# A change to a kernel

A Trainium2 kernel in Tile. Each change is traced through the code before it is run; then its result is given, and at the end why.

## The kernel

This version passes the check below. Parts that the changes do not touch are left out, as marked.

~~~python
# ... lines 1 to 3 stand in the diff
import concourse.tile as tile
from concourse import mybir
from concourse._compat import with_exitstack
from concourse.masks import make_identity
F32 = mybir.dt.float32
F32R = mybir.dt.float32r
AF = mybir.ActivationFunctionType
ALU = mybir.AluOpType
AX = mybir.AxisListType
PSUM = bass.MemoryType.PSUM
DRAM = bass.MemoryType.DRAM
P = 128
T = 512
GROUP = 8
HEADS = 8
D = 32
QUAD = 4
KG = HEADS * D // P
EPS = 1e-5
def group_norm_scales(nc, small, psum, tag, stats, gmat, eps_t):
    out = []
    for k in range(stats.shape[1]):
        mv = small.tile([P, 2], F32, name="gn_mv")
        nc.vector.bn_aggr(mv, stats[:, k, :, :].rearrange("p a s -> p (a s)"))
        ps = psum.tile([P, T], F32, name="gn_mean_ps", tag=tag)
        nc.tensor.matmul(ps[:, 0:1], lhsT=gmat, rhs=mv[:, 0:1], start=True, stop=True)
        sc = small.tile([P, 2], F32, name="gn_sc", bufs=4)
        nc.vector.tensor_copy(sc[:, 0:1], ps[:, 0:1])
        d = small.tile([P, 1], F32, name="gn_d")
        nc.vector.tensor_sub(d, mv[:, 0:1], sc[:, 0:1])
        e = small.tile([P, 1], F32, name="gn_e")
        nc.vector.scalar_tensor_tensor(e, d, d, mv[:, 1:2], ALU.mult, ALU.add)
        ps2 = psum.tile([P, T], F32, name="gn_var_ps", tag=tag)
        nc.tensor.matmul(ps2[:, 0:1], lhsT=gmat, rhs=e, start=True, stop=True)
        sd = small.tile([P, 1], F32, name="gn_sd")
        nc.scalar.activation(sd, ps2[:, 0:1], AF.Sqrt, bias=eps_t)
        nc.vector.reciprocal(sc[:, 1:2], sd)
        out.append(sc)
    return out
class Slots:
    def __init__(self):
        self.now = 0
        self.waiting = []
    def start(self, slot, gen):
        self.waiting.append([slot, gen])
    def run(self):
        for entry in list(self.waiting):
            if entry[0] <= self.now:
                try:
                    entry[0] = self.now + (next(entry[1]) or 1)
# ... lines 54 to 64 stand in the diff
    KD = DI // P
    R = w["W_dtT"].shape[0]
    NP = w["W_xpT"].shape[1]
    N = (NP - R) // 2
    HID = w["W1T"].shape[1]
# ... lines 70 to 91 stand in the diff
        return t
    def load_vec(name, src, k):
        t = wp.tile([P, k], F32, name=name)
        nc.sync.dma_start(t, src.rearrange("(k p) -> p k", p=P))
        return t
    gamma = load_vec("gamma", w["gamma"], KC)
    beta = load_vec("beta", w["beta"], KC)
    w_in = load_rows("w_in", w["W_inT"], KC)
    conv_w = wp.tile([P, KD, TAPS], F32, name="conv_w")
    nc.sync.dma_start(conv_w, w["conv_w"].rearrange("(k p) o t -> p k (o t)", p=P))
    conv_b = load_vec("conv_b", w["conv_b"], KD)
    w_xp = load_rows("w_xp", w["W_xpT"], KD)
    b_dt = load_vec("b_dt", w["b_dt"], KD)
# ... lines 105 to 111 stand in the diff
    b_1 = load_vec("b_1", w["b1"], KH)
    w_2 = load_rows("w_2", w["W2T"], KH)
    b_2 = load_vec("b_2", w["b2"], KC)
# ... lines 115 to 453 stand in the diff
        self.v = pool.tile([groups, P, L // P, P], F32, name="v_dram")
        self.x = pool.tile([groups, P, L], F32, name="x_dram")
    def image(self, b):
        return self.x[b * KG : (b + 1) * KG].rearrange("g c t -> (g c) t")
def load_stack(nc, dst, src, which):
    src = src.rearrange("s c h t -> s c (h t)")
    dst = dst.rearrange("p h t -> p (h t)").bitcast(F32)
    for i in range(2):
        if which:
            nc.sync.dma_start(dst[2 * i * D : 2 * (i + 1) * D, :], src.rearrange("s c x -> (s c) x"))
        else:
            for j in range(2):
                nc.sync.dma_start(dst[(2 * i + j) * D : (2 * i + j + 1) * D, :], src[i])
@with_exitstack
def attention_block(ctx, tc, b, stats, consts, w, out, scratch, range_t):
    nc = tc.nc
    ident, gmat, _, eps_t = consts
    C, L = out.shape
    KC = C // P
    NT = L // T
# ... lines 474 to 476 left out
    wp = ctx.enter_context(tc.tile_pool(name=f"l1w{b}", bufs=1))
    ps_s = ctx.enter_context(tc.tile_pool(name=f"l1pss{b}", bufs=2, space=PSUM))
    ps_a = ctx.enter_context(tc.tile_pool(name=f"l1psa{b}", bufs=1, space=PSUM))
    ps_2 = ctx.enter_context(tc.tile_pool(name=f"l1ps2{b}", bufs=1, space=PSUM))
    ps_o = ctx.enter_context(tc.tile_pool(name=f"l1pso{b}", bufs=1, space=PSUM))
# ... lines 482 to 486 left out
    p1 = ctx.enter_context(tc.tile_pool(name=f"l1p1{b}", bufs=1))
    p2 = ctx.enter_context(tc.tile_pool(name=f"l1p2{b}", bufs=2))
    kp = ctx.enter_context(tc.tile_pool(name=f"l1k{b}", bufs=NT + 1))
    ep = ctx.enter_context(tc.tile_pool(name=f"l1e{b}", bufs=6))
    keys = {}
# ... lines 492 to 503 left out
        with tc.tile_pool(name=f"l1p{b}", bufs=2) as pp:
# ... lines 505 to 528 left out
                halves = pp.tile([P, 2, KC, T], F32R, name="halves")
# ... lines 530 to 573 left out
    tiles = {}
# ... lines 575 to 601 left out
    def values(s):
        i, c = divmod(s, NC)
        g = i // NT
        if c == 0:
            tiles[i].po = ps_o.tile([P, T], F32, name="po")
        for h in range(4):
            nc.tensor.matmul(
                tiles[i].po[h * D : (h + 1) * D, :],
                lhsT=v[:, c, g * P + h * D : g * P + (h + 1) * D],
                rhs=todo[s].e[h // 2][:, h % 2, :],
                start=(c == 0),
                stop=(c == NC - 1),
            )
        del todo[s]
# ... lines 616 to 620 left out
            tile_.acc = ps_a.tile([P, 2, T], F32, name="acc")
# ... lines 622 to 625 left out
        acc, acc_p = tile_.acc, tile_.acc_p
# ... lines 627 to 642 left out
        acc = p1.tile([P, 3, T], F32, name="acc_sb")
        nc.vector.tensor_copy(acc[:, 0:2, :], d.acc)
        nc.vector.tensor_add(acc[:, 2, :], d.acc_2, d.acc_p[:, 0, :])
        po = p1.tile([P, T], F32, name="po_sb")
# ... lines 647 to 650 left out
        ps = ps_2.tile([P, T], F32, name="sums_ps", tag="a2")
# ... lines 652 to 657 left out
        nc.scalar.activation(res, res, AF.Identity, bias=b_qkv[:, 2 * KC + g : 2 * KC + g + 1])
        yield
        at = b * KG * NT + i
# ... lines 661 to 671 left out
    with tc.manual_schedule():
        logits(0)
        s = 0
        while s <= S or side.waiting:
# ... lines 676 to 698 left out
    ps = ctx.enter_context(tc.tile_pool(name="range_ps", bufs=1, space=PSUM))
# ... lines 700 to 714 left out
def attention_any_range(ctx, tc, consts, w, out, scratch):
    nc = tc.nc
    ident = consts[0]
    groups, _, L = scratch.x.shape
    B, C, _ = out.shape
    NT = L // T
# ... lines 721 to 723 left out
    p1 = ctx.enter_context(tc.tile_pool(name="g1", bufs=1))
    p2 = ctx.enter_context(tc.tile_pool(name="g2", bufs=2))
    ps = ctx.enter_context(tc.tile_pool(name="gps", bufs=2, space=PSUM))
# ... lines 727 to 731 left out
    with tc.For_i(0, groups, 1) as g:
# ... lines 733 to 737 left out
        bias = p1.tile([P, 1], F32, name="g_bias")
        nc.vector.tensor_copy(bias, bv.rearrange("p b g -> p (b g)")[:, bass.ds(g, 1)])
        with tc.For_i(0, NT, 1) as t:
# ... lines 741 to 745 left out
            for h in range(4):
# ... lines 747 to 764 left out
                po = ps.tile([2 * D, T], F32, name="g_po", bufs=1)
# ... lines 766 to 773 left out
                r = p2.tile([D, T], F32, name="g_r")
                nc.vector.reciprocal(r, po[D : 2 * D, :])
                nc.vector.tensor_mul(o[h * D : (h + 1) * D, :], po[0:D, :], r)
            nc.vector.scalar_tensor_tensor(o, o, bias, x, ALU.add, ALU.add)
            nc.sync.dma_start(out[bass.ds(g, 1), :, bass.ds(t * T, T)].rearrange("o c t -> (o c) t"), o)
@with_exitstack
def conv_preact_kernel(ctx: ExitStack, tc: tile.TileContext, x: bass.AP, w: dict, out: bass.AP):
    nc = tc.nc
    B, C, L = x.shape
    KC = C // P
    NT = L // T
    const = ctx.enter_context(tc.tile_pool(name="const", bufs=1))
    ident = const.tile([P, P], F32, name="ident")
    make_identity(nc, ident)
    gmat = const.tile([P, P], F32, name="gmat")
    nc.sync.dma_start(gmat, w["group_mean"])
    lnmat = const.tile([P, P], F32, name="lnmat")
    nc.vector.memset(lnmat, 1.0 / C)
    eps_t = const.tile([P, 1], F32, name="eps_t")
    nc.vector.memset(eps_t, EPS)
# ... lines 794 to 810 stand in the diff
def kernel(**inputs):
    import concourse.bacc as bacc
    import numpy as np
    from concourse.bass_utils import run_bass_kernel_spmd
    given = {n: np.asarray(a) for n, a in inputs.items()}
    B, C, H, W = given["x"].shape
    arrays = {"x": given["x"].reshape(B, C, H * W)}
    for name in ("gamma", "beta", "conv_w", "conv_b", "b_dt", "D", "b1", "b2"):
        arrays[name] = given[f"L0_conv_{name}"]
    for name in ("W_in", "W_xp", "W_dt", "W_out", "W1", "W2"):
        arrays[f"{name}T"] = given[f"L0_conv_{name}"].T
    arrays["qkv_wT"] = given["L1_conv_qkv_w"].T
    arrays["qkv_b"] = given["L1_conv_qkv_b"]
    qkv = np.arange(3 * C).reshape(3 * KG, 4, D)
    qkv[: 2 * KG] = qkv[: 2 * KG].transpose(0, 2, 1).reshape(2 * KG, 4, D)
    for name in ("qkv_wT", "qkv_b"):
        arrays[name] = arrays[name][..., qkv.reshape(-1)]
    arrays["group_mean"] = np.kron(np.eye(P // GROUP), np.ones((GROUP, GROUP))).astype(np.float32) / GROUP
    A_log = given["L0_conv_A_log"]
    R, (DI, N) = given["L0_conv_W_dt"].shape[1], A_log.shape
    arrays["A_log"] = A_log.reshape(-1, P // QUAD, QUAD, N // QUAD, QUAD).transpose(1, 4, 0, 2, 3).reshape(P, -1)
    arrays["sum4"] = np.kron(np.eye(P // QUAD), np.ones((QUAD, 1))).astype(np.float32)
    order = np.arange(P).reshape(P // QUAD, QUAD).T.reshape(-1)
# ... lines 834 to 837 left out
    pick = np.zeros((64 + R + 2 * N, N // QUAD, P // QUAD, QUAD), np.float32)
# ... lines 839 to 852 left out
~~~

## The check

Each version is built for the chip and then run in the instruction-level simulator with its race detector on. The run must end, and the outputs must be finite and agree with the reference within bounds. A version can fail by a data race, a semaphore race, a deadlock, NaN or inf, wrong values, a read of memory that it has not written, or a refusal by the build. The simulator fills memory that was never written with NaN and refuses most reads of bytes that still belong to an earlier tile. Tile gives a tile its slot at its first write; tiles of one tag take their slots in the order in which the code first writes them, while other ready work may be reordered; a deadlock over slots is found when the kernel is built.

## Change 1, to the kernel above

~~~diff
--- before.py
+++ after.py
@@ -1,3 +1,5 @@
+import heapq
+import itertools
 import math
 from contextlib import ExitStack
 import concourse.bass as bass
@@ -54,11 +56,148 @@
                 except StopIteration:
                     self.waiting.remove(entry)
         self.now += 1
+class Ring:
+    def __init__(self, pool, shape, name, bufs, dtype=F32, free=False):
+        self.make = lambda: pool.tile(shape, dtype, name=name, tag=name, bufs=bufs)
+        self.bufs, self.free = bufs, free
+        self.asked = 0
+        self.given = []
+class Buf:
+    def __init__(self, ring=None, parts=1, tile=None):
+        self.ring, self.parts, self.tile = ring, parts, tile
+        self.left, self.free, self.given = 0, 0.0, False
+    def __getitem__(self, part):
+        return (self, part)
+class Plan:
+    HANDOVER = 0.2
+    TABLE = 1.3
+    TABLES = {"exp": "natural_log_exp_and_others", "gelu": "gelu_and_others", "silu": "silu_and_others"}
+    class Task:
+        pass
+    def __init__(self, nc):
+        self.nc = nc
+        self.tasks = []
+        self.writer, self.readers = {}, {}
+    @staticmethod
+    def keys(items):
+        for item in items:
+            if isinstance(item, Buf):
+                for part in range(item.parts):
+                    yield item, part
+            else:
+                yield item
+    def add(self, engine, due, cost, emit, reads=(), writes=(), tables=(), lands=0.0):
+        task = Plan.Task()
+        task.engine, task.due, task.cost, task.emit = engine, due, cost, emit
+        task.tables, task.lands, task.at = tables, lands, len(self.tasks)
+        deps = set()
+        reads, writes = list(self.keys(reads)), list(self.keys(writes))
+        for key in reads:
+            deps.add(self.writer.get(key))
+        for key in writes:
+            deps.add(self.writer.get(key))
+            deps.update(self.readers.get(key, ()))
+        for key in reads:
+            self.readers.setdefault(key, []).append(task)
+        for key in writes:
+            self.writer[key], self.readers[key] = task, []
+        deps -= {None, task}
+        task.deps, task.behind = len(deps), []
+        task.ready, task.start = 0.0, None
+        for dep in deps:
+            dep.behind.append(task)
+        task.bufs = list({id(b): b for b, _ in reads + writes}.values())
+        for buf in task.bufs:
+            if buf.ring and not buf.left:
+                buf.turn = buf.ring.asked
+                buf.ring.asked += 1
+            buf.left += 1
+        self.tasks.append(task)
+    def room(self, task, now):
+        for buf in task.bufs:
+            ring = buf.ring
+            if not ring or buf.given:
+                continue
+            if not ring.free and len(ring.given) < buf.turn:
+                return False
+            if len(ring.given) >= ring.bufs:
+                old = ring.given[-ring.bufs]
+                if old.left or old.free > now:
+                    return False
+        return True
+    def order(self):
+        waiting = {}
+        for task in self.tasks:
+            waiting.setdefault(task.engine, [])
+            if not task.deps:
+                waiting[task.engine].append(task)
+        free = dict.fromkeys(waiting, 0.0)
+        times, now = [0.0], 0.0
+        table = None
+        out = []
+        dues = sorted(self.tasks, key=lambda task: task.due)
+        oldest = 0
+        while len(out) < len(self.tasks):
+            now = heapq.heappop(times)
+            while times and times[0] <= now:
+                heapq.heappop(times)
+            for engine, tasks in waiting.items():
+                if free[engine] > now:
+                    continue
+                while dues[oldest].start is not None and oldest + 1 < len(dues):
+                    oldest += 1
+                best = None
+                for task in tasks:
+                    if task.ready <= now and task.due <= dues[oldest].due + HORIZON:
+                        rank = (task.due + (SWITCH if task.tables and table not in task.tables else 0), task.at)
+                        if (best is None or rank < best[0]) and self.room(task, now):
+                            best = rank, task
+                if best is None:
+                    continue
+                task = best[1]
+                tasks.remove(task)
+                out.append(task)
+                task.table = None
+                end = now + task.cost
+                if task.tables and table not in task.tables:
+                    table = task.table = task.tables[0]
+                    end += self.TABLE
+                task.start = now
+                free[engine] = end
+                done = end + task.lands
+                heapq.heappush(times, end)
+                heapq.heappush(times, now)
+                task.new = [buf for buf in task.bufs if buf.ring and not buf.given]
+                for buf in task.new:
+                    buf.ring.given.append(buf)
+                    buf.given = True
+                for buf in task.bufs:
+                    buf.left -= 1
+                    buf.free = max(buf.free, done + self.HANDOVER)
+                    if not buf.left:
+                        heapq.heappush(times, buf.free)
+                for other in task.behind:
+                    other.deps -= 1
+                    other.ready = max(other.ready, done + (0 if other.engine == engine else self.HANDOVER))
+                    if not other.deps:
+                        waiting[other.engine].append(other)
+                        heapq.heappush(times, other.ready)
+        return out
+    def issue(self):
+        for task in self.order():
+            if task.table:
+                self.nc.scalar.preload_act_table_set(self.TABLES[task.table])
+            for buf in task.new:
+                buf.tile = buf.ring.make()
+            task.emit()
+SWITCH = 6
+HORIZON = 24
 @with_exitstack
-def mamba_block(ctx, tc, b, x, stats_in, stats_out, consts, w, out):
+def mamba_stage(ctx, tc, xs, stats_out, consts, w, outs):
     nc = tc.nc
     ident, gmat, lnmat, eps_t = consts
-    C, L = x.shape
+    IMAGES = len(xs)
+    C, L = xs[0].shape
     KC = C // P
     NT = L // T
     DI = w["conv_w"].shape[0]
@@ -70,22 +209,47 @@
     KH = HID // P
     TAPS = w["conv_w"].shape[2]
     HALO = TAPS - 1
-    PAIRS = KD // 2
     NQ = N // QUAD
+    PQ = P // QUAD
     LOW = 64
     NS = LOW + NP
-    wp = ctx.enter_context(tc.tile_pool(name=f"l0w{b}", bufs=1))
-    p1 = ctx.enter_context(tc.tile_pool(name=f"l0p1{b}", bufs=1))
-    p2 = ctx.enter_context(tc.tile_pool(name=f"l0p2{b}", bufs=2))
-    p3 = ctx.enter_context(tc.tile_pool(name=f"l0p3{b}", bufs=3))
-    rowp = ctx.enter_context(tc.tile_pool(name=f"l0r{b}", bufs=NQ))
-    drp = ctx.enter_context(tc.tile_pool(name=f"l0dr{b}", bufs=2, space=DRAM))
-    ps_y = ctx.enter_context(tc.tile_pool(name=f"l0psy{b}", bufs=1, space=PSUM))
-    ps_d = ctx.enter_context(tc.tile_pool(name=f"l0psd{b}", bufs=1, space=PSUM))
-    ps_a = ctx.enter_context(tc.tile_pool(name=f"l0psa{b}", bufs=2, space=PSUM))
-    ps_bn = ctx.enter_context(tc.tile_pool(name=f"l0psbn{b}", bufs=1, space=PSUM))
-    ps_f = ctx.enter_context(tc.tile_pool(name=f"l0psf{b}", bufs=2, space=PSUM))
-    ps_b = ctx.enter_context(tc.tile_pool(name=f"l0psb{b}", bufs=1, space=PSUM))
+    wp = ctx.enter_context(tc.tile_pool(name="l0w", bufs=1))
+    sb = ctx.enter_context(tc.tile_pool(name="l0s", bufs=2))
+    dr = ctx.enter_context(tc.tile_pool(name="l0d", bufs=2, space=DRAM))
+    ps = ctx.enter_context(tc.tile_pool(name="l0ps", bufs=2, space=PSUM))
+    def ring(name, bufs, n=1, pool=None, rows=P, dtype=F32, free=False):
+        return Ring(pool or sb, [rows, T] if n == 1 else [rows, n, T], name, bufs, dtype, free)
+    mm = ring("mm", 3, pool=ps, free=True)
+    r_yn, r_u, r_z = ring("yn", 3, KC), ring("u", KD + 1), ring("z", KD)
+    r_xm = Ring(sb, [P, HALO + T], "xm", 3)
+    r_tmp = ring("tmp", 3, free=True)
+    r_lw, r_dt = ring("lw", 2), ring("dt", 2)
+    r_dtr, r_dtur = ring("dt_rep", 4, 2), ring("dtu_rep", 4, 2)
+    r_b, r_c = ring("b", NQ), ring("c", NQ)
+    r_da0, r_da1 = ring("da0", 3), ring("da1", 2, pool=ps)
+    r_bn, r_dbu1 = ring("bn", 2, pool=ps), ring("dbu1", 3)
+    r_h, r_y = ring("h", 5, 2), ring("y", 1, pool=ps)
+    r_proj, r_bc = ring("proj", 2), ring("bc", 1, rows=NP)
+    r_hid, r_xb = ring("hid", 1, KH), ring("x_back", 1, KC)
+    r_gn = Ring(sb, [P, 8], "gn", 2)
+    plan = Plan(nc)
+    add = plan.add
+    def image_tile(x, t):
+        return x.rearrange("(k p) l -> p k l", p=P)[:, :, bass.ts(t, T)]
+    stats_in = [wp.tile([P, KC, NT, nc.vector.BN_STATS_DIM], F32, name=f"stats_in{b}") for b in range(IMAGES)]
+    stats_bufs = [Buf(parts=KC * NT, tile=s) for s in stats_in]
+    def first(b, t, due):
+        xt = Buf(r_h)
+        add("SP", due, 0.8, lambda: nc.sync.dma_start(xt.tile, image_tile(xs[b], t)), [], [xt], lands=3.0)
+        for k in range(KC):
+            add(
+                "DVE",
+                due,
+                0.7,
+                lambda k=k: nc.vector.bn_stats(stats_in[b][:, k, t, :], xt.tile[:, k, :]),
+                [xt],
+                [stats_bufs[b][k * NT + t]],
+            )
     def load_rows(name, src, k):
         t = wp.tile([P, k, src.shape[1]], F32, name=name)
         nc.sync.dma_start(t, src.rearrange("(k p) f -> p k f", p=P))
@@ -105,7 +269,7 @@
     d_vec = load_vec("d_vec", w["D"], KD)
     neg_a = wp.tile([P, KD, QUAD, NQ], F32, name="neg_a")
     nc.sync.dma_start(neg_a, w["A_log"].rearrange("p (k j q) -> p k j q", k=KD, j=QUAD))
-    sum4 = wp.tile([P, P // QUAD], F32, name="sum4")
+    sum4 = wp.tile([P, PQ], F32, name="sum4")
     nc.sync.dma_start(sum4, w["sum4"])
     w_out = load_rows("w_out", w["W_outT"], KD)
     w_1 = load_rows("w_1", w["W1T"], KC)
@@ -115,339 +279,330 @@
     nc.scalar.activation(neg_a, neg_a, AF.Exp)
     nc.vector.tensor_scalar_mul(neg_a, neg_a, -1.0)
     diag_d = wp.tile([P, KD, P], F32, name="diag_d")
-    perm = p1.tile([P, P], F32, name="perm", tag="bc")
+    perm = r_yn.make()[:, 0, 0:P]
     nc.sync.dma_start(perm, w["perm"])
     for k in range(KD):
         nc.vector.tensor_scalar_mul(diag_d[:, k, :], perm, d_vec[:, k : k + 1])
-    nc.vector.tensor_scalar_mul(conv_w, conv_w, 0.5)
-    nc.vector.tensor_scalar_mul(conv_b, conv_b, 0.5)
-    nc.vector.tensor_scalar_mul(w_out, w_out, 0.5)
+    taps = wp.tile([P, KD, TAPS, P], F32, name="taps")
+    for k in range(KD):
+        for j in range(TAPS):
+            nc.vector.tensor_scalar_mul(taps[:, k, j, :], ident, conv_w[:, k, j : j + 1])
     w_dt = wp.tile([NS, 2, DI], F32R, name="w_dt")
     nc.gpsimd.memset(w_dt.bitcast(F32), 0.0)
-    w_dt32 = p1.tile([R, DI], F32, name="w_dt32", tag="x_back")
+    pick = wp.tile([NS, NQ, P], F32R, name="pick")
+    w_dt32 = r_yn.make()[:R, 0, :]
     nc.sync.dma_start(w_dt32, w["W_dtT"])
     for row in (0, LOW):
         rows = slice(row, row + R)
         nc.vector.tensor_copy(w_dt[rows, 0, :], w_dt32)
         nc.vector.tensor_sub(w_dt[rows, 1, :], w_dt32, w_dt[rows, 0, :].bitcast(F32))
-    pick32 = p1.tile([NS, NQ, P], F32, name="pick32", tag="hid")
-    nc.sync.dma_start(pick32, w["pick"].rearrange("r (q p) -> r q p", p=P))
-    pick = wp.tile([NS, NQ, P], F32R, name="pick")
-    nc.vector.tensor_copy(pick, pick32)
-    state = wp.tile([P, KD, QUAD, NQ], F32, name="state")
+    pick32 = r_yn.make()[:NS, 0, :]
+    nc.sync.dma_start(pick32, w["pick"])
+    nc.vector.tensor_copy(pick.rearrange("r q p -> r (q p)"), pick32)
+    projs = [wp.tile([NS, T], F32R, name=f"proj{i}") for i in range(2)]
+    for t in projs:
+        nc.gpsimd.memset(t.bitcast(F32), 0.0)
+    r_proj.make = itertools.cycle(projs).__next__
+    state = wp.tile([P, IMAGES, KD, QUAD, NQ], F32, name="state")
     nc.vector.memset(state, 0.0)
-    halo = wp.tile([P, KD, HALO], F32, name="halo")
+    halo = wp.tile([P, IMAGES, KD, HALO], F32, name="halo")
     nc.vector.memset(halo, 0.0)
-    projs = []
-    for i in range(2):
-        t = wp.tile([NS, T], F32R, name=f"projs{i}")
-        nc.gpsimd.memset(t.bitcast(F32), 0.0)
-        projs.append(t)
-    gn = group_norm_scales(nc, p2, ps_f, "mm", stats_in, gmat, eps_t)
-    gn_bias = []
-    for k in range(KC):
-        t = wp.tile([P, 1], F32, name=f"gn_bias{k}")
-        nc.vector.scalar_tensor_tensor(t, gn[k][:, 0:1], -1.0, gn[k][:, 1:2], ALU.mult, ALU.mult)
-        gn_bias.append(t)
+    state_buf = Buf(parts=IMAGES * KD * QUAD * NQ, tile=state)
+    halo_buf = Buf(parts=IMAGES * KD, tile=halo)
+    scales = wp.tile([P, IMAGES, KC, 2], F32, name="scales")
+    scales_buf = Buf(parts=IMAGES * KC, tile=scales)
     def matmul(out, pairs):
         for i, (lhsT, rhs) in enumerate(pairs):
             nc.tensor.matmul(out, lhsT=lhsT, rhs=rhs, start=(i == 0), stop=(i == len(pairs) - 1))
-    def mm_tile(pool):
-        return pool.tile([P, T], F32, name="mm", tag="mm")
-    def image_tile(x, t):
-        return x.rearrange("(k p) l -> p k l", p=P)[:, :, bass.ts(t, T)]
+    def group_norm(b, k, due):
+        s = Buf(r_gn)
+        p1, p2 = Buf(mm), Buf(mm)
+        out = scales_buf[b * KC + k]
+        def aggregate():
+            nc.vector.bn_aggr(s.tile[:, 0:2], stats_in[b][:, k, :, :].rearrange("p a s -> p (a s)"))
+        def spread():
+            nc.vector.tensor_copy(s.tile[:, 2:3], p1.tile[:, 0:1])
+            nc.vector.tensor_sub(s.tile[:, 3:4], s.tile[:, 0:1], s.tile[:, 2:3])
+            nc.vector.scalar_tensor_tensor(
+                s.tile[:, 4:5], s.tile[:, 3:4], s.tile[:, 3:4], s.tile[:, 1:2], ALU.mult, ALU.add
+            )
+        def root():
+            nc.scalar.activation(s.tile[:, 5:6], p2.tile[:, 0:1], AF.Ln, bias=eps_t)
+            nc.scalar.activation(scales[:, b, k, 1:2], s.tile[:, 5:6], AF.Exp, scale=-0.5)
+        def shift():
+            nc.vector.scalar_tensor_tensor(
+                scales[:, b, k, 0:1], s.tile[:, 2:3], -1.0, scales[:, b, k, 1:2], ALU.mult, ALU.mult
+            )
+        add("DVE", due, 0.4, aggregate, [stats_bufs[b][k * NT + t] for t in range(NT)], [s])
+        add("PE", due, 0.4, lambda: matmul(p1.tile[:, 0:1], [(gmat, s.tile[:, 0:1])]), [s], [p1])
+        add("DVE", due, 0.6, spread, [p1], [s])
+        add("PE", due, 0.4, lambda: matmul(p2.tile[:, 0:1], [(gmat, s.tile[:, 4:5])]), [s], [p2])
+        add("ACT", due, 0.6, root, [p2], [s, out], ("exp",))
+        add("DVE", due, 0.2, shift, [s], [out])
     class Tile:
-        def __init__(self):
-            self.b, self.c, self.dt_rep, self.dtu_rep = [], [], {}, {}
+        pass
+    tiles = [Tile() for _ in range(IMAGES * NT)]
+    STEPS = KD * NQ * 2
+    def front(i):
+        b, t = divmod(i, NT)
+        d = tiles[i]
+        due = i * STEPS
+        yn = d.yn = Buf(r_yn, KC)
+        def norm(k):
+            y = yn.tile[:, k, :]
+            nc.scalar.activation(y, y, AF.Identity, bias=scales[:, b, k, 0:1], scale=scales[:, b, k, 1:2])
+        add("SP", due - 46, 0.8, lambda: nc.sync.dma_start(yn.tile, image_tile(xs[b], t)), [], [yn], lands=4.0)
+        for k in range(KC):
+            add("ACT", due - 41, 0.75, lambda k=k: norm(k), [yn[k], scales_buf[b * KC + k]], [yn[k]])
+        mean = Buf(mm)
+        add("PE", due - 40, 1.8, lambda: matmul(mean.tile, [(lnmat, yn.tile[:, k, :]) for k in range(KC)]), [yn], [mean])
+        sq = [Buf(r_tmp) for _ in range(KC)]
+        var = Buf(mm)
+        for k in range(KC):
+            def centre(k=k):
+                nc.vector.tensor_sub(yn.tile[:, k, :], yn.tile[:, k, :], mean.tile)
+            add("DVE", due - 39, 0.7, centre, [mean], [yn[k]])
+            square = lambda k=k: nc.scalar.activation(sq[k].tile, yn.tile[:, k, :], AF.Square)
+            add("ACT", due - 38, 0.65, square, [yn[k]], [sq[k], var] if k == 0 else [sq[k]])
+        def rstd():
+            nc.scalar.activation(var.tile, var.tile, AF.Ln, bias=eps_t)
+            nc.scalar.activation(var.tile, var.tile, AF.Exp, scale=-0.5)
+        add("PE", due - 37, 1.9, lambda: matmul(var.tile, [(lnmat, s.tile) for s in sq]), sq, [var])
+        add("ACT", due - 36, 1.25, rstd, [], [var], ("exp",))
+        for k in range(KC):
+            def scale(k=k):
+                y = yn.tile[:, k, :]
+                nc.vector.scalar_tensor_tensor(y, y, gamma[:, k : k + 1], var.tile, ALU.mult, ALU.mult)
+            def shift(k=k):
+                y = yn.tile[:, k, :]
+                nc.scalar.activation(y, y, AF.Identity, bias=beta[:, k : k + 1])
+            add("DVE", due - 35, 0.75, scale, [var], [yn[k]])
+            add("ACT", due - 34, 0.75, shift, [], [yn[k]])
+        d.u = [Buf(r_u) for _ in range(KD)]
+        for k in range(KD):
+            conv(d, b, k, due - 33 + 4 * k)
+        pp, bc = Buf(mm), Buf(r_bc)
+        proj = d.proj = Buf(r_proj)
+        d.bc = Buf(parts=1)
+        def project():
+            matmul(pp.tile[:NP, :], [(w_xp[:, k, :], d.u[k].tile) for k in range(KD)])
+        def halves():
+            nc.vector.tensor_sub(proj.tile[LOW:NS, :], pp.tile[:NP, :], proj.tile[:NP, :].bitcast(F32))
+        def store_bc():
+            d.bc.tile = dr.tile([2 * N, T], F32, name="bc_dram")
+            nc.sync.dma_start(d.bc.tile, bc.tile[R:NP, :])
+        add("PE", due - 14, 3.6, project, d.u, [pp, proj, bc])
+        add("ACT", due - 13, 0.6, lambda: nc.scalar.copy(proj.tile[:NP, :], pp.tile[:NP, :]), [pp], [proj])
+        add("ACT", due - 13, 0.6, lambda: nc.scalar.copy(bc.tile, pp.tile[:NP, :]), [pp], [bc])
+        add("SP", due - 12, 0.8, store_bc, [bc], [d.bc], lands=2.0)
+        add("DVE", due - 12, 0.7, halves, [pp, proj], [proj])
+        d.dt, d.dtu = [None] * KD, [None] * KD
+        for k in range(KD):
+            softplus(d, k, due - 12 + 3 * k + (4 if k else 0))
+    def conv(d, b, k, due):
+        px, pc, xm = Buf(mm), Buf(mm), Buf(r_xm, 2)
+        h = halo_buf[b * KD + k]
+        def project():
+            matmul(px.tile, [(w_in[:, c, bass.ts(k, P)], d.yn.tile[:, c, :]) for c in range(KC)])
+        def convolve():
+            matmul(pc.tile, [(taps[:, k, j, :], xm.tile[:, j : j + T]) for j in range(TAPS)])
+        def silu():
+            nc.scalar.activation(d.u[k].tile, pc.tile, AF.Silu, bias=conv_b[:, k : k + 1])
+        add("PE", due, 1.8, project, [d.yn], [px, xm])
+        add("POOL", due, 0.2, lambda: nc.gpsimd.tensor_copy(xm.tile[:, 0:HALO], halo[:, b, k, :]), [h], [xm[0]])
+        add("ACT", due + 1, 0.6, lambda: nc.scalar.copy(xm.tile[:, HALO:], px.tile), [px], [xm[1]])
+        add("POOL", due + 2, 0.2, lambda: nc.gpsimd.tensor_copy(halo[:, b, k, :], xm.tile[:, T:]), [xm], [h])
+        add("PE", due + 2, 3.6, convolve, [xm], [pc, d.u[k]])
+        add("ACT", due + 4, 0.6, silu, [pc], [d.u[k]], ("silu",))
+    def softplus(d, k, due):
+        pd, dt, lw, w1 = Buf(mm), Buf(r_dt), Buf(r_lw), Buf(r_tmp)
+        bias = b_dt[:, k : k + 1]
+        d.dt[k], d.dtu[k] = Buf(), Buf()
+        def exps():
+            nc.scalar.activation(dt.tile, pd.tile, AF.Relu, bias=bias)
+            nc.scalar.activation(pd.tile, pd.tile, AF.Abs, bias=bias)
+            nc.scalar.activation(pd.tile, pd.tile, AF.Exp, scale=-1.0)
+        def logs():
+            nc.scalar.activation(lw.tile, pd.tile, AF.Ln, bias=1.0)
+            nc.scalar.activation(w1.tile, pd.tile, AF.Identity, bias=1.0)
+        def rest():
+            nc.vector.scalar_tensor_tensor(w1.tile, w1.tile, -1.0, pd.tile, ALU.add, ALU.subtract)
+        def store(buf, src, name):
+            buf.tile = dr.tile([P, T], F32, name=name, bufs=2 * KD)
+            nc.sync.dma_start(buf.tile, src.tile)
+        add("PE", due, 0.8, lambda: matmul(pd.tile, [(w_dt[:, i, bass.ts(k, P)], d.proj.tile) for i in range(2)]), [d.proj], [pd, dt, lw])
+        add("ACT", due + 1, 1.95, exps, [], [pd, dt], ("exp",))
+        add("ACT", due + 1, 1.2, logs, [pd], [lw, w1], ("exp",))
+        add("DVE", due + 2, 0.7, rest, [pd], [w1])
+        add("POOL", due + 3, 1.27, lambda: nc.gpsimd.tensor_sub(lw.tile, lw.tile, w1.tile), [w1], [lw])
+        add("POOL", due + 3, 1.27, lambda: nc.gpsimd.tensor_add(dt.tile, dt.tile, lw.tile), [lw], [dt])
+        add("SP", due + 3.5, 0.8, lambda: store(d.dt[k], dt, "dt_dram"), [dt], [d.dt[k]], lands=2.0)
+        add("POOL", due + 3.5, 1.27, lambda: nc.gpsimd.tensor_mul(lw.tile, dt.tile, d.u[k].tile), [dt, d.u[k]], [lw])
+        add("SP", due + 4, 0.8, lambda: store(d.dtu[k], lw, "dtu_dram"), [lw], [d.dtu[k]], lands=2.0)
+    def gate(d, k, due):
+        pz, z = Buf(mm), Buf(r_z)
+        d.z.append(z)
+        def project():
+            matmul(pz.tile, [(w_in[:, c, bass.ds(DI + k * P, P)], d.yn.tile[:, c, :]) for c in range(KC)])
+        add("PE", due, 1.8, project, [d.yn], [pz, z])
+        add("ACT", due + 1, 0.6, lambda: nc.scalar.activation(z.tile, pz.tile, AF.Silu), [pz], [z], ("silu",))
+    def back(i):
+        b, t = divmod(i, NT)
+        d = tiles[i]
+        due = (i + 1) * STEPS + 3
+        yn = d.yn
+        for m in range(KC):
+            po = Buf(mm)
+            def project(k, po=po, m=m):
+                nc.tensor.matmul(
+                    po.tile, lhsT=w_out[:, k, bass.ts(m, P)], rhs=d.z[k].tile, start=(k == 0), stop=(k == KD - 1)
+                )
+            for k in range(0, KD, 2):
+                reads = d.z if k == 0 else d.z[k : k + 2]
+                add("PE", due + 2 * m, 1.9, lambda k=k, project=project: (project(k), project(k + 1)), reads, [po])
+            add(
+                "DVE",
+                due + 2 * m + 1,
+                0.7,
+                lambda m=m, po=po: nc.vector.tensor_add(yn.tile[:, m, :], yn.tile[:, m, :], po.tile),
+                [po],
+                [yn[m]],
+            )
+        hid = Buf(r_hid, KH)
+        xt = Buf(r_xb, KC)
+        add("SP", due + 6, 0.8, lambda: nc.sync.dma_start(xt.tile, image_tile(xs[b], t)), [], [xt], lands=4.0)
+        for f in range(KH):
+            ph = Buf(mm)
+            def up(f=f, ph=ph):
+                matmul(ph.tile, [(w_1[:, c, bass.ts(f, P)], yn.tile[:, c, :]) for c in range(KC)])
+            def gelu(f=f, ph=ph):
+                nc.scalar.activation(hid.tile[:, f, :], ph.tile, AF.Gelu, bias=b_1[:, f : f + 1])
+            add("PE", due + 5 + 1.5 * f, 1.9, up, [yn], [ph, hid] if f == 0 else [ph])
+            add("ACT", due + 6 + 1.5 * f, 0.7, gelu, [ph], [hid[f]], ("gelu",))
+        for m in range(KC):
+            acc = Buf(mm)
+            def down(f, acc=acc, m=m):
+                if f == 0:
+                    nc.tensor.matmul(acc.tile, lhsT=ident, rhs=yn.tile[:, m, :], start=True, stop=False)
+                for f in (f, f + 1):
+                    nc.tensor.matmul(
+                        acc.tile, lhsT=w_2[:, f, bass.ts(m, P)], rhs=hid.tile[:, f, :], start=False, stop=(f == KH - 1)
+                    )
+            for f in range(0, KH, 2):
+                reads = [hid, yn[m]] if f == 0 else [hid[f], hid[f + 1]]
+                add("PE", due + 19 + 4 * m + f / 2, 2.7 if f == 0 else 1.8, lambda f=f, down=down: down(f), reads, [acc])
+            def end(m=m, acc=acc):
+                x = xt.tile[:, m, :]
+                nc.vector.scalar_tensor_tensor(x, acc.tile, b_2[:, m : m + 1], x, ALU.add, ALU.add)
+                nc.vector.bn_stats(stats_out[b][:, m, t, :], x)
+            add("DVE", due + 24 + 4 * m, 1.45, end, [acc], [xt[m]])
+        add("SP", due + 29, 0.8, lambda: nc.sync.dma_start(image_tile(outs[b], t), xt.tile), [xt], [], lands=3.0)
     class Step:
-        def __init__(self):
-            self.da = [None, None]
-    tiles = [Tile() for _ in range(NT)]
-    LEAD_STEPS, LEAD = 4, 6
-    def front(t):
-        d = tiles[t]
-        yn = d.yn = p3.tile([P, KC, T], F32, name="yn")
-        nc.sync.dma_start(yn, image_tile(x, t))
-        yield 3
-        for k in range(KC):
-            nc.scalar.activation(
-                yn[:, k, :], yn[:, k, :], AF.Identity, bias=gn_bias[k], scale=gn[k][:, 1:2]
-            )
-        yield
-        mean = mm_tile(ps_f)
-        matmul(mean, [(lnmat, yn[:, k, :]) for k in range(KC)])
-        yield
-        for k in range(KC):
-            nc.vector.tensor_sub(yn[:, k, :], yn[:, k, :], mean)
-        yield
-        sq = [p3.tile([P, T], F32, name="sq", tag="th", bufs=4) for _ in range(KC)]
-        for k in range(KC):
-            nc.scalar.activation(sq[k], yn[:, k, :], AF.Square)
-        yield 3
-        var = mm_tile(ps_f)
-        matmul(var, [(lnmat, sq[k]) for k in range(KC)])
-        nc.scalar.preload_act_table_set("natural_log_exp_and_others")
-        nc.scalar.activation(var, var, AF.Ln, bias=eps_t)
-        nc.scalar.activation(var, var, AF.Exp, scale=-0.5)
-        yield
-        for k in range(KC):
-            nc.vector.scalar_tensor_tensor(
-                yn[:, k, :], yn[:, k, :], gamma[:, k : k + 1], var, ALU.mult, ALU.mult
-            )
-        yield
-        for k in range(KC):
-            nc.scalar.activation(yn[:, k, :], yn[:, k, :], AF.Identity, bias=beta[:, k : k + 1])
-        yield
-        u = d.u = [p3.tile([P, 2, T], F32, name="u") for _ in range(PAIRS)]
-        parts = Slots()
-        for k, at in enumerate((0, 2, 5, 7)):
-            parts.start(at, conv(d, k))
-        while parts.waiting:
-            parts.run()
-            yield
-        pp = mm_tile(ps_f)
-        for k in range(KD):
-            nc.tensor.matmul(
-                pp[:NP, :], lhsT=w_xp[:, k, :], rhs=u[k // 2][:, k % 2, :], start=(k == 0), stop=(k == KD - 1)
-            )
-            if k == 1:
-                yield
-        proj = d.proj = projs[t % 2]
-        nc.scalar.copy(proj[:NP, :], pp[:NP, :])
-        bc = p1.tile([NP, T], F32, name="bc")
-        nc.scalar.copy(bc, pp[:NP, :])
-        d.bc = drp.tile([2 * N, T], F32, name="bc_dram")
-        nc.sync.dma_start(d.bc, bc[R:NP, :])
-        yield
-        nc.vector.tensor_sub(proj[LOW:NS, :], pp[:NP, :], proj[:NP, :].bitcast(F32))
-        yield
-        d.dt, d.dtu = [], []
-        parts = Slots()
-        for k in range(KD):
-            parts.start(2 * k, softplus(d, k))
-        while parts.waiting:
-            parts.run()
-            yield
-    def conv(d, k):
-        px = mm_tile(ps_f)
-        matmul(px, [(w_in[:, c, bass.ts(k, P)], d.yn[:, c, :]) for c in range(KC)])
-        xm = p3.tile([P, HALO + T], F32, name="xm")
-        nc.gpsimd.tensor_copy(xm[:, 0:HALO], halo[:, k, :])
-        nc.scalar.copy(xm[:, HALO:], px)
-        nc.scalar.activation(px, px, AF.Identity, bias=conv_b[:, k : k + 1], scale=conv_w[:, k, HALO : HALO + 1])
-        yield
-        nc.gpsimd.tensor_copy(halo[:, k, :], xm[:, T:])
-        for j in range(HALO):
-            nc.vector.scalar_tensor_tensor(px, xm[:, j : j + T], conv_w[:, k, j : j + 1], px, ALU.mult, ALU.add)
-            if j == 0:
-                yield
-        yield
-        th = p3.tile([P, T], F32, name="th", tag="th", bufs=4)
-        nc.scalar.activation(th, px, AF.Tanh)
-        yield
-        nc.vector.scalar_tensor_tensor(d.u[k // 2][:, k % 2, :], th, 1.0, px, ALU.add, ALU.mult)
-    def softplus(d, k):
-        pd = mm_tile(ps_f)
-        matmul(pd, [(w_dt[:, i, bass.ts(k, P)], d.proj) for i in range(2)])
-        bias = b_dt[:, k : k + 1]
-        dt = p2.tile([P, T], F32, name="dt")
-        if k == 0:
-            nc.scalar.preload_act_table_set("natural_log_exp_and_others")
-        nc.scalar.activation(dt, pd, AF.Relu, bias=bias)
-        nc.scalar.activation(pd, pd, AF.Abs, bias=bias)
-        nc.scalar.activation(pd, pd, AF.Exp, scale=-1.0)
-        lw = p2.tile([P, T], F32, name="sp_l")
-        nc.scalar.activation(lw, pd, AF.Ln, bias=1.0)
-        w1 = p3.tile([P, T], F32, name="sp_w", tag="th", bufs=4)
-        nc.scalar.activation(w1, pd, AF.Identity, bias=1.0)
-        yield 2
-        nc.vector.scalar_tensor_tensor(w1, w1, -1.0, pd, ALU.add, ALU.subtract)
-        yield
-        nc.gpsimd.tensor_sub(lw, lw, w1)
-        nc.gpsimd.tensor_add(dt, dt, lw)
-        d.dt.append(drp.tile([P, T], F32, name="dt_dram", bufs=2 * KD))
-        nc.sync.dma_start(d.dt[k], dt)
-        dtu = p2.tile([P, T], F32, name="dtu")
-        nc.gpsimd.tensor_mul(dtu, dt, d.u[k // 2][:, k % 2, :])
-        d.dtu.append(drp.tile([P, T], F32, name="dtu_dram", bufs=2 * KD))
-        nc.sync.dma_start(d.dtu[k], dtu)
-    def gate(d, k):
-        d.z.append(p2.tile([P, T], F32, name="z", bufs=KD + 1))
-        pz = mm_tile(ps_b)
-        matmul(pz, [(w_in[:, c, bass.ds(DI + k * P, P)], d.yn[:, c, :]) for c in range(KC)])
-        th = p3.tile([P, T], F32, name="th_z", tag="th", bufs=4)
-        nc.scalar.activation(th, pz, AF.Tanh, scale=0.5)
-        yield
-        nc.vector.scalar_tensor_tensor(d.z[k], th, 1.0, pz, ALU.add, ALU.mult)
-    def back(t):
-        d = tiles[t]
-        yn, z = d.yn, d.z
-        for m in range(KC):
-            po = mm_tile(ps_b)
-            for k in range(KD):
-                nc.tensor.matmul(
-                    po,
-                    lhsT=w_out[:, k, bass.ts(m, P)],
-                    rhs=z[k],
-                    start=(k == 0),
-                    stop=(k == KD - 1),
-                )
-                if k % 2:
-                    yield
-            nc.vector.tensor_add(yn[:, m, :], yn[:, m, :], po)
-            yield
-        hid = p1.tile([P, KH, T], F32, name="hid")
-        xt = p1.tile([P, KC, T], F32, name="x_back")
-        nc.sync.dma_start(xt, image_tile(x, t))
-        for f in range(KH):
-            ph = mm_tile(ps_b)
-            matmul(ph, [(w_1[:, c, bass.ts(f, P)], yn[:, c, :]) for c in range(KC)])
-            nc.scalar.activation(hid[:, f, :], ph, AF.Gelu, bias=b_1[:, f : f + 1])
-            yield 3 if f == 1 else 1
-        nc.gpsimd.tensor_add(xt, xt, yn)
-        yield 5
-        for m in range(KC):
-            acc = mm_tile((ps_b, ps_f)[m])
-            for f in range(KH):
-                nc.tensor.matmul(
-                    acc, lhsT=w_2[:, f, bass.ts(m, P)], rhs=hid[:, f, :], start=(f == 0), stop=(f == KH - 1)
-                )
-                if f % 2:
-                    yield
-            slots.start(slots.now + 1, finish(t, xt, acc, m))
-    def finish(t, xt, acc, m):
-        nc.vector.scalar_tensor_tensor(xt[:, m, :], acc, b_2[:, m : m + 1], xt[:, m, :], ALU.add, ALU.add)
-        nc.vector.bn_stats(stats_out[:, m, t, :], xt[:, m, :])
-        if m == KC - 1:
-            nc.sync.dma_start(image_tile(out, t), xt)
-        yield
-    STEPS = KD * NQ * 2
-    LAG = 3
-    BUSY = (4, 10, 15, 21, 24, 26, 28, 30)
+        pass
     steps = {}
     def where(g):
-        t, r = divmod(g, STEPS)
+        i, r = divmod(g, STEPS)
         k, r = divmod(r, NQ * 2)
-        return t, k, r // 2, r % 2 * 2
+        return i, k, r // 2, r % 2 * 2
     def pooled(g):
-        return g % STEPS not in BUSY
-    def load_row(t, name, qd, at):
-        row = rowp.tile([P, T], F32, name=name)
-        src = tiles[t].bc[at + qd * QUAD : at + (qd + 1) * QUAD, :]
-        nc.sync.dma_start(row, src.partition_broadcast(P // QUAD))
+        return g % 4 != 3
+    def load_rep(g, name, src, ring_):
+        i, k, _, quarter = where(g)
+        rep = Buf(ring_, 2)
+        def load():
+            rows = src.tile.rearrange("(c j) t -> c (j t)", j=QUAD)[:, quarter * T : (quarter + 2) * T]
+            nc.sync.dma_start(rep.tile, rows.unsqueeze(1).to_broadcast([PQ, QUAD, 2 * T]))
+        add("SP", g - 7, 0.8, load, [src], [rep], lands=4.5)
+        return rep
+    def load_row(g, ring_, at):
+        i, _, qd, _ = where(g)
+        row = Buf(ring_)
+        def load():
+            src = tiles[i].bc.tile[at + qd * QUAD : at + (qd + 1) * QUAD, :]
+            nc.sync.dma_start(row.tile, src.partition_broadcast(PQ))
+        add("SP", g - 5, 0.8, load, [tiles[i].bc], [row], lands=4.0)
         return row
-    def load_rep(src, name, quarter, bufs):
-        rep = p2.tile([P, 2, T], F32, name=name, bufs=bufs)
-        rows = src.rearrange("(c j) t -> c (j t)", j=QUAD)[:, quarter * T : (quarter + 2) * T]
-        nc.sync.dma_start(rep, rows.unsqueeze(1).to_broadcast([P // QUAD, QUAD, 2 * T]))
-        return rep
-    def loads(s):
-        t, k, qd, quarter = where(s + 6)
-        if qd == 0 and t < NT:
-            d = tiles[t]
-            d.dtu_rep[k, quarter] = load_rep(d.dtu[k], "dtu_rep", quarter, 4)
-            d.dt_rep[k, quarter] = load_rep(d.dt[k], "dt_rep", quarter, 4)
-        for ahead, rows, at in ((6, "b", 0), (4, "c", N)):
-            t, k, qd, quarter = where(s + ahead)
-            if k == 0 and quarter == 0 and t < NT:
-                getattr(tiles[t], rows).append(load_row(t, rows, qd, at))
-    def broadcast_b(g):
-        t, k, qd, quarter = where(g)
+    def step(g):
+        i, k, qd, quarter = where(g)
+        b = i // NT
+        d = tiles[i]
+        s = steps[g] = Step()
+        if qd == 0:
+            d.dtu_rep[quarter] = load_rep(g, "dtu_rep", d.dtu[k], r_dtur)
+            d.dt_rep[quarter] = load_rep(g, "dt_rep", d.dt[k], r_dtr)
+        if k == 0 and quarter == 0:
+            d.b.append(load_row(g, r_b, 0))
+            d.c.append(load_row(g, r_c, N))
+        dt, dtu, rows_b, rows_c = d.dt_rep[quarter], d.dtu_rep[quarter], d.b[qd], d.c[qd]
+        states = [((b * KD + k) * QUAD + quarter + j) * NQ + qd for j in range(2)]
+        da = [Buf(r_da0), Buf(r_da1)]
+        bn, dbu1 = Buf(r_bn), Buf(r_dbu1)
+        h = s.h = Buf(r_h, 2)
+        def decay(j):
+            scale = neg_a[:, k, quarter + j, qd : qd + 1]
+            nc.scalar.activation(da[j].tile, dt.tile[:, j, :], AF.Exp, scale=scale)
+        def broadcast_b():
+            matmul(bn.tile, [(pick[:, qd, :], d.proj.tile)])
+        def times_b(engine, out, j, rows):
+            engine.tensor_mul(out.tile, dtu.tile[:, j, :], rows.tile)
+        def scan(j):
+            dbu = dbu1 if j else bn
+            initial = state[:, b, k, quarter + j, qd : qd + 1]
+            nc.vector.tensor_tensor_scan(h.tile[:, j, :], da[j].tile, dbu.tile, initial, ALU.mult, ALU.add)
+        def keep():
+            nc.scalar.copy(state[:, b, k, quarter : quarter + 2, qd : qd + 1], h.tile[:, :, T - 1 : T])
+        def times_c():
+            nc.gpsimd.tensor_tensor(h.tile, h.tile, rows_c.tile.unsqueeze(1).to_broadcast([P, 2, T]), ALU.mult)
+        for j in range(2):
+            add("ACT", g - 6 + j, 0.71, lambda j=j: decay(j), [dt[j]], [da[j]], ("exp",))
+        add("PE", g - 6, 0.4, broadcast_b, [d.proj], [bn])
+        if pooled(g):
+            add("POOL", g - 6, 1.27, lambda: times_b(nc.gpsimd, dbu1, 1, rows_b), [dtu[1], rows_b], [dbu1])
+        else:
+            add("DVE", g, 0.7, lambda: times_b(nc.vector, dbu1, 1, bn), [dtu[1], bn], [dbu1])
+        add("DVE", g, 0.7, lambda: times_b(nc.vector, bn, 0, bn), [dtu[0]], [bn])
+        for j, dbu in ((1, dbu1), (0, bn)):
+            add("DVE", g, 1.27, lambda j=j: scan(j), [da[j], dbu, state_buf[states[j]]], [h[j]])
+        add("ACT", g - 6, 0.25, keep, [h], [state_buf[at] for at in states])
+        add("POOL", g - 4, 2.36, times_c, [rows_c], [h])
         if quarter == 0:
-            bn = ps_bn.tile([P, T], F32, name="bn")
-            nc.tensor.matmul(bn, lhsT=pick[:, qd, :], rhs=tiles[t].proj, start=True, stop=True)
-            tiles[t].bn = bn
-    def decay(g, j):
-        t, k, qd, quarter = where(g)
-        da = (ps_a if j else p2).tile([P, T], F32, name=f"da{j}", **({} if j else {"bufs": 3}))
-        scale = neg_a[:, k, quarter + j, qd : qd + 1]
-        nc.scalar.activation(da, tiles[t].dt_rep[k, quarter][:, j, :], AF.Exp, scale=scale)
-        steps[g].da[j] = da
-    def times_b(g):
-        t, k, qd, quarter = where(g)
-        s = steps[g]
-        s.dbu1 = p3.tile([P, T], F32, name="dbu1")
-        if pooled(g):
-            nc.gpsimd.tensor_mul(s.dbu1, tiles[t].dtu_rep[k, quarter][:, 1, :], tiles[t].b[qd])
-    def scan(g):
-        t, k, qd, quarter = where(g)
-        s = steps[g]
-        d = tiles[t]
-        dtu = d.dtu_rep[k, quarter]
-        dbu0 = ps_d.tile([P, T], F32, name="dbu0")
-        if not pooled(g):
-            nc.vector.tensor_mul(s.dbu1, dtu[:, 1, :], d.bn)
-        nc.vector.tensor_mul(dbu0, dtu[:, 0, :], d.bn)
-        h = s.h = p3.tile([P, 2, T], F32, name="h", bufs=LAG + 2)
-        for j, dbu in ((1, s.dbu1), (0, dbu0)):
-            initial = state[:, k, quarter + j, qd : qd + 1]
-            nc.vector.tensor_tensor_scan(h[:, j, :], s.da[j], dbu, initial, ALU.mult, ALU.add)
-    def times_c(g):
-        t, k, qd, quarter = where(g)
-        h = steps[g].h
-        nc.gpsimd.tensor_copy(state[:, k, quarter : quarter + 2, qd : qd + 1], h[:, :, T - 1 : T])
-        nc.gpsimd.tensor_tensor(h, h, tiles[t].c[qd].unsqueeze(1).to_broadcast([P, 2, T]), ALU.mult)
-    def add_up(g):
-        t, k, qd, quarter = where(g)
-        d = tiles[t]
+            return
         if qd == 0:
-            d.y = ps_y.tile([P, T], F32, name="y")
-            nc.tensor.matmul(d.y, lhsT=diag_d[:, k, :], rhs=d.u[k // 2][:, k % 2, :], start=True, stop=False)
-        for j in range(QUAD):
-            nc.tensor.matmul(
-                d.y[j * (P // QUAD) : (j + 1) * (P // QUAD), :],
-                lhsT=sum4,
-                rhs=steps[g + j // 2].h[:, j % 2, :],
-                start=False,
-                stop=(qd == NQ - 1),
-            )
+            d.y = Buf(r_y)
+        y = d.y
+        pair = [steps.pop(g - 1), steps.pop(g)]
+        def add_up():
+            if qd == 0:
+                nc.tensor.matmul(y.tile, lhsT=diag_d[:, k, :], rhs=d.u[k].tile, start=True, stop=False)
+            for j in range(QUAD):
+                nc.tensor.matmul(
+                    y.tile[j * PQ : (j + 1) * PQ, :],
+                    lhsT=sum4,
+                    rhs=pair[j // 2].h.tile[:, j % 2, :],
+                    start=False,
+                    stop=(qd == NQ - 1),
+                )
+        add("PE", g - 3, 1.9 if qd == 0 else 1.1, add_up, [s.h for s in pair] + ([d.u[k]] if qd == 0 else []), [y])
         if qd == NQ - 1:
-            slots.start(slots.now, times_z(d, k))
-        del steps[g], steps[g + 1]
-    def times_z(d, k):
-        nc.vector.tensor_mul(d.z[k], d.y, d.z[k])
-        yield
-    slots = Slots()
+            add("DVE", g + 2.5, 0.7, lambda: nc.vector.tensor_mul(d.z[k].tile, y.tile, d.z[k].tile), [y], [d.z[k]])
+    for b in range(IMAGES):
+        for t in range(NT):
+            first(b, t, -60 + 10 * b)
+    for b in range(IMAGES):
+        for k in range(KC):
+            group_norm(b, k, -48 + 10 * b)
+    front(0)
+    for i, d in enumerate(tiles):
+        d.z, d.b, d.c, d.dt_rep, d.dtu_rep = [], [], [], {}, {}
+        if i + 1 < len(tiles):
+            front(i + 1)
+        for k in range(KD):
+            gate(d, k, i * STEPS + 8 * k - 1)
+            for g in range(NQ * 2):
+                step(i * STEPS + k * NQ * 2 + g)
+        back(i)
     with tc.manual_schedule():
-        for _ in front(0):
-            pass
-        G = NT * STEPS
-        def ahead(g):
-            loads(g)
-            if 0 <= g + 2 < G:
-                steps[g + 2] = Step()
-                decay(g + 2, 0)
-                times_b(g + 2)
-        for g in range(-6, 0):
-            ahead(g)
-            if 0 <= g + 2:
-                decay(g + 2, 1)
-        broadcast_b(0)
-        for t in range(NT):
-            d = tiles[t]
-            d.z = []
-            for k, at in enumerate((1, 11, 19, 22)):
-                slots.start(t * STEPS + at, gate(d, k))
-            slots.start((t + 1) * STEPS + 3, back(t))
-            if t + 1 < NT:
-                gen = front(t + 1)
-                if t == 0:
-                    for _ in range(LEAD_STEPS):
-                        next(gen)
-                slots.start(t * STEPS - (LEAD if t > 0 else 0), gen)
-        while slots.waiting or slots.now <= G + LAG:
-            g = slots.now
-            if g < G:
-                ahead(g)
-                scan(g)
-                times_c(g)
-            slots.run()
-            if g + 2 < G:
-                decay(g + 2, 1)
-            if g + 1 < G:
-                broadcast_b(g + 1)
-            if g % 2 and LAG <= g < G + LAG:
-                add_up(g - LAG)
+        plan.issue()
 class Scratch:
     def __init__(self, pool, groups, L):
         self.qk = pool.tile([groups, 2, L // T, 2, D, 4, T], F32, name="qk_dram")
@@ -794,17 +949,10 @@
     consts = (ident, gmat, lnmat, eps_t)
     scratch = Scratch(ctx.enter_context(tc.tile_pool(name="scratch", bufs=1, space=DRAM)), B * KG, L)
     range_t = const.tile([P, 2, B * KG * NT], F32, name="range_t")
+    stats1 = [const.tile([P, KC, NT, nc.vector.BN_STATS_DIM], F32, name=f"stats1{b}") for b in range(B)]
+    mamba_stage(tc, [x[b] for b in range(B)], stats1, consts, w, [scratch.image(b) for b in range(B)])
     for b in range(B):
-        stats0 = const.tile([P, KC, NT, nc.vector.BN_STATS_DIM], F32, name=f"stats0{b}")
-        stats1 = const.tile([P, KC, NT, nc.vector.BN_STATS_DIM], F32, name=f"stats1{b}")
-        with tc.tile_pool(name=f"first{b}", bufs=4) as pool:
-            for t in range(NT):
-                xt = pool.tile([P, KC, T], F32, name="x_first")
-                nc.sync.dma_start(xt, x[b].rearrange("(k p) l -> p k l", p=P)[:, :, bass.ts(t, T)])
-                for k in range(KC):
-                    nc.vector.bn_stats(stats0[:, k, t, :], xt[:, k, :])
-        mamba_block(tc, b, x[b], stats0, stats1, consts, w, scratch.image(b))
-        attention_block(tc, b, stats1, consts, w, out[b], scratch, range_t)
+        attention_block(tc, b, stats1[b], consts, w, out[b], scratch, range_t)
     flag = out_of_range(tc, range_t)
     with tc.If(flag > 0):
         attention_any_range(tc, consts, w, out, scratch)
~~~

### Trace

1. Hunks in order.
- Imports: `heapq`, `itertools`.
- `Ring`, `Buf`, `Plan`: a build-time list scheduler; tiles are made in `issue()` at a buffer's first task.
- `mamba_stage`: all images at once; SBUF pools `l0w` and `l0s`, PSUM tags mm, da1, bn, y; `first` uses ring h.
- Constants: `perm`, `w_dt32`, `pick32` borrow tag yn; new `taps` and `scales`; the 0.5 factors go; `projs` are cycled; `state` and `halo` gain an image index.
- `group_norm`, `front`, `conv`, `softplus`, `gate`, `back`, `step` become tasks: Silu replaces Tanh, the convolution moves to TensorE, `bn` is multiplied in place, `keep` moves to ScalarE.
- Top level: `stats1` per image, one `mamba_stage`, then attention.

2. Shapes. The old lists `(0, 2, 5, 7)` and `(1, 11, 19, 22)` give KD=4. `BUSY` up to 30 and gates at `8 * k` give STEPS=32, NQ=4, N=16. The name gives C=256, KC=2. Dues `5 + 1.5 * f` ending before 19 suggest KH=8. `pick32` is `[:NS, 0, :]`, 512 wide = NQ·P. `w_dt32` is 512 wide = DI. `xt = Buf(r_h)` is [P,2,T], which equals [P,KC,T]. All agree.

3. PSUM: mm 3 + da1 2 + bn 2 + y 1 = 8 banks, the count the Trainium skill's page "PSUM — Partial Sum Buffer" gives. It fits exactly. POOL tasks touch halo, xm, lw, w1, dt, u, dtu, dbu1, rows and h, all SBUF. A second rule of that page: a VectorE instruction takes at most one tensor input from PSUM. `times_b(nc.vector, bn, 0, bn)` reads dtu (SBUF) and bn. Scan j=1 reads da1 (PSUM) with dbu1; scan j=0 reads da0 with bn (PSUM). `rest`, `halves`, `scale`, `end` have one each. Legal.

4. SBUF. New rings in KiB: yn 12, u 10, z 8, xm about 6.1, tmp 6, lw 4, dt 4, reps 32, b and c 16, da0 6, dbu1 6, h 20, bc 2, hid 16, x_back 4: about 152. Old: yn 12, th 8, u 12, xm 6.1, dbu1 6, h 20, dt/sp_l/dtu 12, z 10, reps 32, da0 6, rows 16, bc 2, hid 16, x_back 4: about 162. `taps` adds 4·TAPS·0.5 KiB, 8 for four taps. Statistics for both images add under 2. The total is about level with the old one; the absolute sum needs L and lines left out.

5. Arithmetic. Old: px was half the convolution, so (tanh+1)·px = silu(conv). Old z = (tanh(pz/2)+1)·pz = 2·silu, offset by `w_out` × 0.5. New: Silu directly, with all three halvings removed. `convolve` sums diag(w_j)·`xm[:, j : j + T]` for j up to HALO, whose last slice is px itself; bias enters in `silu`. The removed `tensor_add(xt, xt, yn)` returns as the `ident` matmul with `start=True`. Group norm: exp(−0.5·ln(var+eps)), `scales[...,0]` = −mean·rstd. Consistent.

6. `bn` in place. It is now broadcast every step, so overwriting loses nothing. In unpooled steps (g=3, 7) `dbu1` reads bn first; the later task writes `[bn]`, and `deps.update(self.readers...)` holds it behind that read. `keep` reads h before `times_c` writes it, by the same line. The order of adds puts `halo` of tile i+1 after tile i, and state likewise. `y`: the diag matmul with `start=True` covers the whole bank, quadrant matmuls accumulate; one slot.

7. First writes. Tasks often claim a buffer they do not write (`[px, xm]`, `[pd, dt, lw]`, `[pz, z]`). Are tiles of a tag still written in make order? xm, dt, lw, z, u: writers follow their claims with dues rising in k. On mm, `var` is made at ACT `square` k=0 but written at due−37 by PE; another mm tile may be written between. `room` only grants a claim once the buffer three back has all tasks emitted, so at most three unfinished mm tiles exist and a slot is free or freeing from earlier instructions. No Tile slot cycle follows. `projs` alternate by turn; rows NP..LOW stay memset.

8. Can the planner itself stall? `order()` pops `times`; if nothing can start the heap empties. Two blockers: `room` (ring turns and full rings) and `task.due <= dues[oldest].due + HORIZON`. Turns follow add order: first, group norm, front(0), front(1), steps(0), back(0), front(2).

9. Prologue with two images. `first(0)` dues −60, h turns 0..NT−1, each freed by its own `bn_stats`. `first(1)` at −50, group norm 0 at −48, group norm 1 at −38, front(0) from −46. Every wait points at a due within 24. r_gn with 2 slots: turn 2 awaits turn 0, due −48. Clear.

10. Ring u, 5 slots. front(0) takes turns 0–3, front(1) turns 4–7. Conv dues for tile 1: 32−33+4k = −1, 3, 7, 11; the claim is `convolve` at +2: 1, 5, 9, 13. Turn 5 (due 5) needs u0[0] finished: its last reader is `add_up` at g=1, due −2. Turn 6 (due 9) needs u0[1]: g=9, due 6. Turn 7 (due 13) needs u0[2]: g=17, due 14. Tile 2 turn 8 (due 33) needs u0[3], due 22. Within horizon.

11. Cross-ring cycle through mm? While `convolve` waits for u, px is already released by the copy and pc is claimed together with u, so no mm slot is held. `[pd, dt, lw]`, `[pp, proj, bc]`, `[pz, z]`, `[ph, hid]` claim jointly too. `po` waits to read all `d.z` before claiming. `logs` claims tmp while holding pd; tmp holders are sq (freed by the var matmul, whose slot was claimed at the first square) and w1. Two sq plus one w1 fill tmp, and w1 drains through DVE and POOL. During centring, mean and var hold two of three mm slots.

12. Other rings. yn turn 3 (due 50) needs yn0, last read by `down` at 35+19+4 = 58: gap 8. z turn 4 (gate of tile 1, due 31) needs z0[0], read by `back` at 35–37, which needs times_z at 33.5. proj(2) due 50 needs steps(0). bc drains by `store_bc`. b and c row qd of tile 1 (due 27+2qd) needs tile 0 steps 25+2qd, due up to 31. Reps: k of four slots two back, finished. h: pair plus next fit in five. DRAM dt: tile 2 stores near due 56, tile 0 loads ended at 18. All gaps are below 24, so no stall appears.

13. Startup tiles on tag yn: three makes into three slots, each read by constant setup emitted earlier, so yn0 gets a slot. Whether "silu_and_others" is a shipped set, and whether `AF.Silu` is simulated, the Trainium skill does not say beyond listing Silu among the functions. Lines 834–852 (`pick`, `perm` shapes) are left out.

14. Weighing. No certain fault appears in the printed lines. Semaphores are Tile's, and emission order respects declared reads and writes. The riskiest new access is the in-place product on `bn` in PSUM, closed by `deps.update(self.readers.get(key, ()))`. Residual risks are SBUF space, a table name, and a planner stall. The forecast is a pass.

Verdict before the run: it passes the check (chance of passing: 62 in 100).

### Result

The version passed the check. It also gave the right result on a Trainium2 chip.

## Why change 1 passed

A near version read memory that it had not written, or went out of bounds:

~~~text
RuntimeError: Attempt to read data for sbuf tensor proj_369 (id: 74) accessed memory that's potentially conflicting with
  - proj_158 (line 60, id: 37)
~~~

From that version to this one:

~~~diff
--- before.py
+++ after.py
@@ -1,3 +1,4 @@
 import heapq
+import itertools
 import math
 from contextlib import ExitStack
@@ -190,5 +191,5 @@
                 buf.tile = buf.ring.make()
             task.emit()
-SWITCH = 2
+SWITCH = 6
 HORIZON = 24
 @with_exitstack
@@ -229,5 +230,5 @@
     r_bn, r_dbu1 = ring("bn", 2, pool=ps), ring("dbu1", 3)
     r_h, r_y = ring("h", 5, 2), ring("y", 1, pool=ps)
-    r_proj, r_bc = ring("proj", 2, rows=NS, dtype=F32R), ring("bc", 1, rows=NP)
+    r_proj, r_bc = ring("proj", 2), ring("bc", 1, rows=NP)
     r_hid, r_xb = ring("hid", 1, KH), ring("x_back", 1, KC)
     r_gn = Ring(sb, [P, 8], "gn", 2)
@@ -299,6 +300,8 @@
     nc.sync.dma_start(pick32, w["pick"])
     nc.vector.tensor_copy(pick.rearrange("r q p -> r (q p)"), pick32)
-    for _ in range(r_proj.bufs):
-        nc.gpsimd.memset(r_proj.make().bitcast(F32), 0.0)
+    projs = [wp.tile([NS, T], F32R, name=f"proj{i}") for i in range(2)]
+    for t in projs:
+        nc.gpsimd.memset(t.bitcast(F32), 0.0)
+    r_proj.make = itertools.cycle(projs).__next__
     state = wp.tile([P, IMAGES, KD, QUAD, NQ], F32, name="state")
     nc.vector.memset(state, 0.0)
~~~

The weak place is the gap in `proj`. Each image tile writes two row ranges: `nc.scalar.copy(proj.tile[:NP, :], ...)` and `halves`, which writes `proj.tile[LOW:NS, :]`. The `w_dt` matmul in `softplus` and `broadcast_b` read `d.proj.tile` whole, all NS rows. Rows NP up to LOW = 64 are written by the startup memset alone. R is not printed, so the gap's width is not known.

The deciding rule comes from the check as stated: the simulator refuses most reads of bytes that still belong to an earlier tile.

In the near version the memsets went to throwaway tiles, `r_proj.make().bitcast(F32)`, and `issue()` then made a fresh tile of the same tag. The message shows this: `proj_369` reads bytes conflicting with `proj_158`, likely one of the memset tiles. The reader is likely one of those two matmuls.

The same full-height reads stand in the passing kernel. They are protected by `projs = [wp.tile([NS, T], F32R, ...)]`, the memset on each, and `r_proj.make = itertools.cycle(projs).__next__`: the tile read is the tile zeroed. The ring keeps `bufs` = 2, so `room` holds turn 2 until every task on turn 0 is emitted, and Tile orders the rewrite behind those reads. The near version on a chip: not run.

The trace in hindsight. Step 7 held the deciding fact in one line: "`projs` alternate by turn; rows NP..LOW stay memset". It did not quote the two matmuls that read those rows, and step 14 ranked the in-place `bn` product as riskiest instead. Step 13 is false on one point: it counts the shape of `pick` among the left-out lines, but line 838, `pick = np.zeros((64 + R + 2 * N, N // QUAD, P // QUAD, QUAD), np.float32)`, is printed. Step 2 inferred KD, NQ and KH from constants, step 4 assumed four taps and could not form the absolute total, and step 13 rested on left-out lines for the filling of `pick` and for `perm`. The result settles the open doubts of steps 13 and 14: SBUF fits, "silu_and_others" and `AF.Silu` are accepted, and the planner does not stall.

To carry over. When a buffer that is zeroed once and later only partly rewritten moves into a ring or tag, list the rows its readers span against the rows each new tile writes. The leftover rows must have been zeroed under the same tile that is read, not under an earlier tile in that slot.
